# A change to a kernel

A Trainium2 kernel in Tile for eight cores. Each change is traced through the code before it is run; then its result is given, and at the end why.

## The inputs

From the reference program:

~~~python
kernel_name = 'mk_seq_postln_d1_jaxref_r4_5ff5ba'
~~~

The reference program's inputs, by name, type and shape, before any split over the cores:

~~~text
L0_attn_x: bfloat16 [4, 1024, 512]
L0_attn_wq: bfloat16 [512, 512]
L0_attn_bq: bfloat16 [512]
L0_attn_wk: bfloat16 [512, 512]
L0_attn_bk: bfloat16 [512]
L0_attn_wv: bfloat16 [512, 512]
L0_attn_bv: bfloat16 [512]
L0_attn_wo: bfloat16 [512, 512]
L0_attn_bo: bfloat16 [512]
L0_ffn_gate_w: bfloat16 [8, 512]
L0_ffn_w_gate: bfloat16 [8, 256, 512]
L0_ffn_w_up: bfloat16 [8, 256, 512]
L0_ffn_w_down: bfloat16 [8, 512, 256]
L0_ffn_sh_gate: bfloat16 [512, 512]
L0_ffn_sh_up: bfloat16 [512, 512]
L0_ffn_sh_down: bfloat16 [512, 512]
L0_ffn_se_gate_w: bfloat16 [1, 512]
~~~

## The kernel

This version passes the check below.

~~~python
import struct
import concourse.bass as bass
import concourse.tile as tile
from concourse import mybir
from concourse.kernels.custom_comms.mesh import tile_mesh_allgather_device, tile_mesh_alltoall_device
BF = mybir.dt.bfloat16
F32 = mybir.dt.float32
ACT = mybir.ActivationFunctionType
OP = mybir.AluOpType
AX = mybir.AxisListType
S_C = 3.2
SHIFT0 = 10.0
SAFE_LO, SAFE_HI = 1e-30, 1e30
MINUS1X2 = struct.unpack("<f", b"\x80\xbf\x80\xbf")[0]
def input_shard_spec():
    return {
        "L0_attn_x": (("core_a", "core_b"), None, None),
        "L0_attn_wq": ("hbm", None),
        "L0_attn_wk": ("hbm", None),
        "L0_attn_wv": ("hbm", None),
        "L0_attn_bq": ("hbm",),
    }
def kernel(tc, ins, outs):
    nc = tc.nc
    out = outs[0]
    x = ins["L0_attn_x"][0]
    pid = nc.partition_id()
    half = pid % 2
    peer = pid // 2 * 2 + (1 - half)
    with (
        tc.sbuf_pool(name="w", bufs=1) as wp,
        tc.sbuf_pool(name="a", bufs=1) as ap_,
        tc.sbuf_pool(name="wk", bufs=2) as wk,
        tc.psum_pool(name="ps", bufs=2) as psS,
        tc.psum_pool(name="pm", bufs=2) as psM,
        tc.psum_pool(name="pv", bufs=1) as psV,
    ):
        with tc.block(name="main", schedule_with_timeline_sim=True):
            def mm():
                return psM.tile([128, 512], F32, name="mm", tag="mm")
            def loadT(name, src2d, k, rows):
                t = wp.tile([128, k, rows], BF, name=name)
                nc.sync.dma_start_transpose(out=t[:], in_=src2d)
                return t
            xT = ap_.tile([128, 4, 1024], BF, name="xT")
            x_own = x[bass.ds(half * 512, 512), :]
            x_oth = x[bass.ds((1 - half) * 512, 512), :]
            wqT = loadT("wqT", ins["L0_attn_wq"][:, :], 4, 256)
            nc.sync.dma_start_transpose(out=xT[:, :, 0:512], in_=x_oth)
            wkT = loadT("wkT", ins["L0_attn_wk"][:, :], 4, 256)
            nc.sync.dma_start_transpose(out=xT[:, :, 512:1024], in_=x_own)
            wvT = loadT("wvT", ins["L0_attn_wv"][:, :], 4, 256)
            woT = wp.tile([128, 4, 512], BF, name="woT")
            wo = ins["L0_attn_wo"]
            nc.sync.dma_start_transpose(out=woT[:, 0:2, :], in_=wo[:, bass.ds(half * 256, 256)])
            nc.sync.dma_start_transpose(out=woT[:, 2:4, :], in_=wo[:, bass.ds((1 - half) * 256, 256)])
            shgT = loadT("shgT", ins["L0_ffn_sh_gate"][:, :], 4, 512)
            shuT = loadT("shuT", ins["L0_ffn_sh_up"][:, :], 4, 512)
            shdT = loadT("shdT", ins["L0_ffn_sh_down"][:, :], 4, 512)
            wgT = loadT("wgT", ins["L0_ffn_w_gate"][:, :, :].flatten_outer_dims(), 4, 2048)
            wuT = loadT("wuT", ins["L0_ffn_w_up"][:, :, :].flatten_outer_dims(), 4, 2048)
            wdT = loadT("wdT", ins["L0_ffn_w_down"][:, :, :].flatten_outer_dims(), 2, 4096)
            bqT = wp.tile([128, 2], BF, name="bqT")
            bvT = wp.tile([128, 4], BF, name="bvT")
            bv = ins["L0_attn_bv"]
            with nc.allow_non_contiguous_dma(reason="bias vectors"):
                nc.gpsimd.dma_start(out=bqT[:], in_=ins["L0_attn_bq"][:].rearrange("(j p) -> p j", p=128))
                for i, h0 in ((0, half), (2, 1 - half)):
                    nc.gpsimd.dma_start(out=bvT[:, i:i + 2],
                                        in_=bv[bass.ds(h0 * 256, 256)].rearrange("(j p) -> p j", p=128))
            bo = wp.tile([1, 512], BF, name="bo")
            nc.gpsimd.dma_start(out=bo[:], in_=ins["L0_attn_bo"][:].rearrange("(o c) -> o c", o=1))
            g9 = wp.tile([9, 512], BF, name="g9")
            nc.gpsimd.dma_start(out=g9[0:8, :], in_=ins["L0_ffn_gate_w"][:, :])
            nc.gpsimd.dma_start(out=g9[8:9, :], in_=ins["L0_ffn_se_gate_w"][:, :])
            xres = ap_.tile([128, 4, 512], BF, name="xres")
            nc.sync.dma_start(out=xres[:], in_=x_own.rearrange("(j p) c -> p j c", p=128))
            wz = wp.tile([128, 512], BF, name="wz")
            nc.vector.memset(wz[:], 0.0)
            pw = mm()
            for _ in range(16):
                nc.tensor.matmul(pw[:], lhsT=wz[:, 0:128], rhs=wz[:], start=True, stop=True)
            QA = ap_.tile([128, 2, 1024], BF, name="QA")
            QB = ap_.tile([128, 2, 1024], BF, name="QB")
            KA = ap_.tile([128, 2, 1024], BF, name="KA")
            KB = ap_.tile([128, 2, 1024], BF, name="KB")
            V = ap_.tile([128, 8, 8, 33], BF, name="V")
            warm = wp.tile([128, 1], F32, name="warm")
            nc.vector.memset(warm[:], 0.0)
            nc.scalar.activation(out=warm[:], in_=warm[:], func=ACT.Exp)
            mhalf = wp.tile([128, 1], F32, name="mhalf")
            nc.vector.memset(mhalf[:], -0.5)
            E = wp.tile([128, 128], BF, name="E")
            nc.vector.memset(E[:], 0.0)
            for src, dst in ((0, 32), (64, 96), (32, 0), (96, 64)):
                nc.vector.memset(E[src:src + 32, dst:dst + 1], S_C * S_C / 256.0)
            nc.vector.memset(V[:, :, :, 32:33], 1.0)
            for j0, j1 in ((0, 1), (1, 2)):
                for t, eng in ((KA, nc.vector), (KB, nc.gpsimd)):
                    for r in (32, 96):
                        eng.memset(t[r:r + 1, j0:j1, :].bitcast(F32), MINUS1X2)
            onesq = wp.tile([128, 128], BF, name="onesq")
            nc.vector.memset(onesq[:], 1.0)
            ones1 = wp.tile([1, 128], BF, name="ones1")
            nc.vector.memset(ones1[:], 1.0)
            identf = wp.tile([128, 128], F32, name="identf")
            ident = wp.tile([128, 128], BF, name="ident")
            nc.gpsimd.memset(identf[:], 0.0)
            nc.gpsimd.affine_select(out=identf[:], in_=identf[:], compare_op=OP.not_equal,
                                    fill=1.0, base=0, pattern=[[-1, 128]], channel_multiplier=1)
            nc.vector.tensor_copy(ident[:], identf[:])
            RS = 1.0 / 32.0 ** 0.5
            bqs = wp.tile([128, 2], F32, name="bqs")
            nc.vector.tensor_scalar(out=bqs[:], in0=bqT[:], scalar1=RS, scalar2=None, op0=OP.mult)
            ksum = ap_.tile([128, 4, 2], F32, name="ksum")
            kneg = ap_.tile([128, 4], F32, name="kneg")
            kss = ap_.tile([128, 4], F32, name="kss")
            Ejs, qsqs = {}, {}
            def k_proj(j):
                kr = wk.tile([128, 1024], BF, name="kraw")
                for hh in range(2):
                    p = mm()
                    for c in range(4):
                        nc.tensor.matmul(p[:], lhsT=wkT[:, c, j * 128:(j + 1) * 128],
                                         rhs=xT[:, c, hh * 512:(hh + 1) * 512],
                                         start=(c == 0), stop=(c == 3))
                    nc.scalar.activation(out=kr[:, hh * 512:(hh + 1) * 512], in_=p[:], func=ACT.Identity,
                                         accum_out=ksum[:, j, hh:hh + 1])
                nc.vector.tensor_scalar(out=kneg[:, j:j + 1], in0=ksum[:, j, 0:1], scalar1=ksum[:, j, 1:2],
                                        scalar2=-1.0 / 1024, op0=OP.add, op1=OP.mult)
                sqj = wk.tile([128, 256], BF, name="sqj")
                nc.scalar.activation(out=sqj[:], in_=kr[:, 0:256], func=ACT.Square,
                                     bias=kneg[:, j:j + 1], accum_out=kss[:, j:j + 1])
                Ej = wk.tile([128, 128], BF, name="Ej")
                nc.vector.tensor_scalar(out=Ej[:], in0=E[:], scalar1=kss[:, j:j + 1], scalar2=None, op0=OP.mult)
                for eng, dst, do, so in ((nc.vector, KA, 0, 0), (nc.vector, KA, 64, 64),
                                         (nc.vector, KB, 0, 32), (nc.vector, KB, 64, 96)):
                    eng.tensor_scalar(out=dst[do:do + 32, j, :], in0=kr[so:so + 32, :],
                                      scalar1=kneg[so:so + 32, j:j + 1], scalar2=None, op0=OP.add)
                Ejs[j] = Ej
            def k_shift(j, hh):
                p2 = mm()
                nc.tensor.matmul(p2[:], lhsT=Ejs[j][:], rhs=qsqs.pop((j, hh))[:], start=True, stop=True)
                sh = wk.tile([128, 512], F32, name="sh")
                nc.vector.tensor_scalar(out=sh[:].bitcast(mybir.dt.int32), in0=p2[:].bitcast(mybir.dt.int32),
                                        scalar1=0.5, scalar2=float(0x1FBD1DF5), op0=OP.mult, op1=OP.add)
                for dst, do, so in ((QA, 32, 32), (QA, 96, 96), (QB, 32, 0), (QB, 96, 64)):
                    nc.vector.tensor_scalar(out=dst[do:do + 1, j, hh * 512:(hh + 1) * 512], in0=sh[so:so + 1, :], scalar1=SHIFT0,
                                            scalar2=None, op0=OP.add)
            def q_proj(j, hh):
                p = mm()
                cols = slice(hh * 512, (hh + 1) * 512)
                for c in range(4):
                    nc.tensor.matmul(p[:], lhsT=wqT[:, c, j * 128:(j + 1) * 128], rhs=xT[:, c, cols],
                                     start=(c == 0), stop=(c == 3))
                qr = wk.tile([128, 512], BF, name="qraw", bufs=4)
                nc.scalar.activation(out=qr[:], in_=p[:], func=ACT.Identity, bias=bqs[:, j:j + 1], scale=RS)
                qsq = wk.tile([128, 512], BF, name="qsq", bufs=4)
                nc.vector.tensor_tensor(out=qsq[:], in0=qr[:], in1=qr[:], op=OP.mult)
                qsqs[j, hh] = qsq
                for dst, do, so in ((QA, 0, 0), (QA, 64, 64), (QB, 0, 32), (QB, 64, 96)):
                    nc.gpsimd.tensor_copy(dst[do:do + 32, j, cols], qr[so:so + 32, :])
            def v_proj(i, eng):
                p = mm()
                for k in range(2):
                    kt = 2 * i + k
                    for c in range(4):
                        nc.tensor.matmul(p[:, k * 256:(k + 1) * 256], lhsT=xT[:, c, kt * 128:(kt + 1) * 128],
                                         rhs=wvT[:, c, :], start=(c == 0 and k == 0), stop=(c == 3),
                                         skip_group_check=True)
                src_ = p[:].rearrange("p (k h d) -> p k h d", d=32, k=2)
                if eng == "act":
                    nc.scalar.copy(V[:, 2 * i:2 * i + 2, :, 0:32], src_)
                else:
                    nc.vector.tensor_copy(V[:, 2 * i:2 * i + 2, :, 0:32], src_)
            xresb = xres
            gT = wp.tile([128, 4, 9], BF, name="gT")
            def late_setup():
                p = mm()
                for c in range(4):
                    nc.tensor.matmul(p[:], lhsT=bvT[:, c:c + 1].to_broadcast([128, 128]), rhs=woT[:, c, :],
                                     start=(c == 0), stop=False)
                nc.tensor.matmul(p[:], lhsT=ones1[:], rhs=bo[:], start=False, stop=True)
                bob = ap_.tile([128, 512], F32, name="bob")
                nc.vector.tensor_copy(bob[:], p[:])
                for j in range(4):
                    nc.gpsimd.tensor_tensor(out=xresb[:, j, :], in0=xres[:, j, :], in1=bob[:], op=OP.add)
                pg = psM.tile([128, 4, 16], BF, name="pg", tag="mm")
                for c in range(4):
                    nc.tensor.transpose(pg[:, c, 0:9], g9[:, c * 128:(c + 1) * 128], ident[0:9, 0:9])
                nc.vector.tensor_copy(gT[:], pg[:, :, 0:9])
            of = out[:, :, :].flatten_outer_dims().rearrange("(r q p) c -> p q r c", q=4, p=128)
            ctxs = {}
            pending = []
            pvs = {}
            rcs = ap_.tile([128, 8, 8], F32, name="rcs")
            snd = [ap_.tile([128, 8, 256], BF, name="snd%d" % i) for i in range(2)]
            rcv = [ap_.tile([128, 8, 256], BF, name="rcv%d" % i) for i in range(2)]
            for t in snd:
                nc.gpsimd.memset(t[:].bitcast(F32), 0.0)
            for i, t in enumerate((woT, shgT, shuT, shdT, wgT, wuT, wdT)):
                nc.gpsimd.tensor_copy(rcv[0][:, 0, i:i + 1], t[:, 1, 0:1])
            def a_qk(pt, j, ab):
                QX, KX = ((QA, KA), (QB, KB))[ab]
                q0 = (pt % 2) * 512 + (pt // 2) * 128
                Ps = []
                for kh in range(2):
                    s = psS.tile([128, 2, 4, 128], F32, name="s", tag="s")
                    for k4 in range(4):
                        kt = kh * 4 + k4
                        for hd in range(2):
                            nc.tensor.matmul(
                                s[:, hd, k4, :],
                                lhsT=KX[64 * hd:64 * hd + 33, j, kt * 128:(kt + 1) * 128],
                                rhs=QX[64 * hd:64 * hd + 33, j, q0:q0 + 128],
                                start=True, stop=True)
                    P = wk.tile([128, 2, 4, 128], BF, name="P", bufs=6)
                    nc.scalar.activation(out=P[:], in_=s[:], func=ACT.Exp)
                    Ps.append(P)
                pending.append((pt, j, ab, Ps))
            def a_pv():
                pt, j, ab, Ps = pending.pop(0)
                if j == 0 and ab == 0:
                    pvs[0] = psV.tile([128, 8, 33], F32, name="pvacc", tag="pvacc")
                pv = pvs[0]
                for kh in range(2):
                    for hd in range(2):
                        head = 4 * j + ab + 2 * hd
                        for k4 in range(4):
                            kt = kh * 4 + k4
                            nc.tensor.matmul(pv[:, head, :], lhsT=Ps[kh][:, hd, k4, :],
                                             rhs=V[:, kt, head, :],
                                             start=(j == 0 and ab == 0 and kh == 0 and hd == 0 and k4 == 0),
                                             stop=(kt == 7), skip_group_check=True)
                if j == 1 and ab == 1:
                    c = pt // 2
                    rc = rcs[:, pt, :]
                    nc.vector.reciprocal(rc, pv[:, :, 32])
                    if pt % 2 == 0:
                        dst = snd[c % 2][:, bass.ds(peer, 1), :].rearrange("p o (h d) -> p (o h) d", d=32)
                    else:
                        ctxs[c] = wk.tile([128, 512], BF, name="ctx", bufs=3)
                        dst = ctxs[c][:, 0:256].rearrange("p (h d) -> p h d", d=32)
                    nc.vector.tensor_tensor(out=dst, in0=pv[:, :, 0:32],
                                            in1=rc.unsqueeze(2).to_broadcast([128, 8, 32]), op=OP.mult)
                    if pt % 2 == 0:
                        tile_mesh_alltoall_device(tc, rcv[c % 2][:], snd[c % 2][:],
                                                  replica_groups=[list(range(8))])
            def layernorm(dst, src, parts=1):
                st = wk.tile([128, nc.vector.BN_STATS_DIM], F32, name="st")
                nc.vector.bn_stats(out=st[:], in_=src)
                mv = wk.tile([128, nc.vector.BN_AGGR_DIM], F32, name="mv")
                nc.vector.bn_aggr(out=mv[:], in_=st[:])
                rs = wk.tile([128, 1], F32, name="rs")
                nc.vector.tensor_scalar(out=rs[:], in0=mv[:, 1:2], scalar1=1e-5, scalar2=None, op0=OP.add)
                nc.gpsimd.tensor_tensor(out=rs[:], in0=rs[:], in1=mhalf[:], op=OP.pow)
                w = 512 // parts
                for i in range(parts):
                    nc.vector.tensor_scalar(out=dst[:, i * w:(i + 1) * w], in0=src[:, i * w:(i + 1) * w],
                                            scalar1=mv[:, 0:1], scalar2=rs[:],
                                            op0=OP.subtract, op1=OP.mult)
            def transpose4(src):
                pt = psM.tile([128, 4, 128], BF, name="pt", tag="mm")
                for c in range(4):
                    nc.tensor.transpose(pt[:, c, :], src[:, c * 128:(c + 1) * 128], ident[:])
                t = wk.tile([128, 4, 128], BF, name="tT", bufs=4)
                nc.vector.tensor_copy(t[:], pt[:])
                return t
            def ffn_head(q, st):
                ctx = ctxs.pop(q)
                nc.vector.tensor_copy(ctx[:, 256:512].unsqueeze(1), rcv[q % 2][:, bass.ds(peer, 1), :])
                cT = transpose4(ctx[:])
                yield
                po = mm()
                for c in range(4):
                    nc.tensor.matmul(po[:], lhsT=cT[:, c, :], rhs=woT[:, c, :], start=(c == 0), stop=(c == 3))
                x1 = wk.tile([128, 512], F32, name="x1")
                nc.vector.tensor_tensor(out=x1[:], in0=po[:], in1=xresb[:, q, :], op=OP.add)
                x2 = wk.tile([128, 512], BF, name="x2")
                layernorm(x2[:], x1[:])
                yield
                x2T = transpose4(x2[:])
                yield
                pr = mm()
                for c in range(4):
                    nc.tensor.matmul(pr[:, 0:9], lhsT=x2T[:, c, :], rhs=gT[:, c, :], start=(c == 0), stop=(c == 3))
                sc = wk.tile([128, 9], F32, name="sc")
                nc.vector.tensor_copy(sc[:], pr[:, 0:9])
                top = wk.tile([128, 8], F32, name="top")
                nc.vector.max(top[:], sc[:, 0:8])
                nm = wk.tile([128, 1], F32, name="nm")
                nc.vector.tensor_scalar(out=nm[:], in0=top[:, 0:1], scalar1=-1.0, scalar2=None, op0=OP.mult)
                ex = wk.tile([128, 8], F32, name="ex")
                nc.scalar.activation(out=ex[:], in_=sc[:, 0:8], func=ACT.Exp, bias=nm[:])
                sg = wk.tile([128, 1], F32, name="sg")
                nc.scalar.activation(out=sg[:], in_=sc[:, 8:9], func=ACT.Tanh, scale=0.5)
                exm = wk.tile([128, 8], F32, name="exm")
                ssum = wk.tile([128, 1], F32, name="ssum")
                nc.vector.scalar_tensor_tensor(out=exm[:], in0=sc[:, 0:8], scalar=top[:, 1:2], in1=ex[:],
                                               op0=OP.is_ge, op1=OP.mult, accum_out=ssum[:])
                nc.vector.reciprocal(ssum[:], ssum[:])
                comb = wk.tile([128, 9], BF, name="comb")
                nc.vector.tensor_scalar(out=comb[:, 0:8], in0=exm[:], scalar1=ssum[:], scalar2=0.5,
                                        op0=OP.mult, op1=OP.mult)
                nc.vector.tensor_scalar(out=comb[:, 8:9], in0=sg[:], scalar1=0.25, scalar2=0.25,
                                        op0=OP.mult, op1=OP.add)
                st["x2"], st["x2T"], st["comb"] = x2, x2T, comb
                yield
                combB = wk.tile([128, 9, 128], BF, name="combB")
                for g0, n in ((5, 4), (1, 4), (0, 1)):
                    pb = mm()
                    for e in range(n):
                        nc.tensor.matmul(pb[:, e * 128:(e + 1) * 128],
                                         lhsT=comb[:, g0 + e:g0 + e + 1].to_broadcast([128, 128]),
                                         rhs=ident[:], start=(e == 0), stop=(e == n - 1), skip_group_check=True)
                    nc.vector.tensor_copy(combB[:, g0:g0 + n, :],
                                          pb[:, 0:n * 128].rearrange("p (e t) -> p e t", t=128))
                st["combB"] = combB
            def ffn_groups(q, st):
                x2T, combB = st["x2T"], st["combB"]
                y = psV.tile([128, 512], F32, name="y", tag="y")
                groups = [(8, 0), (8, 1)] + [(e, 0) for e in range(7, -1, -1)]
                hs = []
                def down(i, last):
                    e, k, h = hs[i]
                    for ht in range(2):
                        rhs = wdT[:, ht, e * 512:(e + 1) * 512] if e < 8 else shdT[:, 2 * k + ht, :]
                        nc.tensor.matmul(y[:], lhsT=h[:, ht, :], rhs=rhs,
                                         start=(i == 0 and ht == 0 and not tail), stop=(last and ht == 1))
                tail = q == 3
                lag = 2 if tail else 1
                if tail:
                    nc.tensor.matmul(y[:], lhsT=ident[:], rhs=st["x2"][:], start=True, stop=False)
                for i, (e, k) in enumerate(groups):
                    if i % 2 and (tail or (q == 2 and i >= 3)):
                        gu2 = psS.tile([128, 2, 2, 2, 128], F32, name="gu2", tag="s")
                        gu = gu2[:, 0]
                    else:
                        gu = psM.tile([128, 2, 2, 128], F32, name="gu", tag="mm")
                    for w, src in enumerate((wgT, wuT) if e < 8 else (shgT, shuT)):
                        base = e * 256 if e < 8 else k * 256
                        for ht in range(2):
                            for c in range(4):
                                nc.tensor.matmul(gu[:, w, ht, :],
                                                 lhsT=src[:, c, base + ht * 128: base + (ht + 1) * 128],
                                                 rhs=x2T[:, c, :], start=(w == 0 and c == 0 and ht == 0),
                                                 stop=(c == 3), skip_group_check=True)
                    th = wk.tile([128, 2, 128], BF, name="th", bufs=3)
                    nc.scalar.activation(out=th[:], in_=gu[:, 0], func=ACT.Tanh, scale=0.5)
                    a = wk.tile([128, 2, 128], BF, name="a_", bufs=3)
                    nc.vector.scalar_tensor_tensor(out=a[:], in0=th[:], scalar=1.0, in1=gu[:, 0],
                                                   op0=OP.add, op1=OP.mult)
                    b = wk.tile([128, 2, 128], BF, name="b_", bufs=3)
                    nc.vector.tensor_tensor(out=b[:], in0=a[:], in1=gu[:, 1], op=OP.mult)
                    h = wk.tile([128, 2, 128], BF, name="h_", bufs=3)
                    nc.vector.tensor_tensor(out=h[:], in0=b[:],
                                            in1=combB[:, e:e + 1, :].to_broadcast([128, 2, 128]), op=OP.mult)
                    hs.append((e, k, h))
                    if i >= lag:
                        down(i - lag, False)
                    yield
                for i in range(len(groups) - lag, len(groups)):
                    down(i, i == len(groups) - 1)
                mine = wk.tile([128, 512], BF, name="mine")
                if tail:
                    layernorm(mine[:], y[:], parts=2)
                else:
                    z = wk.tile([128, 512], F32, name="z")
                    nc.vector.tensor_tensor(out=z[:], in0=y[:], in1=st["x2"][:], op=OP.add)
                    layernorm(mine[:], z[:])
                parts = 2 if tail else 1
                w = 512 // parts
                every = wk.tile([128, parts, 8, w], BF, name="every")
                with tc.collective(replica_groups=[list(range(8))], shared_outs=[every[:]], sems=parts) as cc:
                    for i in range(parts):
                        cc.remote_dma_broadcast_einops(every[:, i], mine[:, i * w:(i + 1) * w],
                                                       remote_sem=cc.sems[i], repeat="R p f -> S p R f")
                    for i in range(parts):
                        cc.wait_inc(cc.sems[i], 16, acquire=[every[:, i]])
                for i in range(parts):
                    nc.sync.dma_start(out=of[:, q, :, i * w:(i + 1) * w], in_=every[:, i])
            def V2(*ks):
                for i in ks:
                    v_proj(i, "act" if i % 2 else "dve")
            astep = [0]
            def A():
                n = astep[0]
                if n >= 32:
                    if pending:
                        a_pv()
                    return False
                astep[0] += 1
                pt, r = divmod(n, 4)
                a_qk(pt, r // 2, r % 2)
                return True
            q_proj(0, 0)
            q_proj(1, 0)
            k_proj(0)
            k_shift(0, 0)
            k_proj(1)
            A()
            V2(0, 1)
            k_shift(1, 0)
            A()
            V2(2, 3)
            A()
            q_proj(0, 1)
            q_proj(1, 1)
            a_pv()
            A()
            a_pv()
            k_shift(0, 1)
            k_shift(1, 1)
            a_pv()
            for _ in range(5):
                A()
                a_pv()
            late_setup()
            def check_rows():
                ok1 = ap_.tile([128, 64], F32, name="ok1")
                okc = ap_.tile([128, 1], F32, name="okc")
                r = rcs[:].rearrange("p q h -> p (q h)")
                nc.vector.tensor_scalar(out=ok1[:], in0=r, scalar1=SAFE_LO, scalar2=None, op0=OP.is_ge)
                nc.vector.scalar_tensor_tensor(out=ok1[:], in0=r, scalar=SAFE_HI, in1=ok1[:],
                                               op0=OP.is_le, op1=OP.mult, accum_out=okc[:])
                okb = ap_.tile([128, 1], BF, name="okb")
                nc.vector.tensor_scalar(out=okb[:], in0=okc[:], scalar1=63.5, scalar2=None, op0=OP.is_ge)
                p = mm()
                nc.tensor.matmul(p[:, 0:1], lhsT=onesq[:], rhs=okb[:], start=True, stop=True)
                oks = ap_.tile([128, 16], BF, name="oks")
                nc.vector.tensor_scalar(out=oks[:], in0=p[:, 0:1].to_broadcast([128, 16]), scalar1=127.5,
                                        scalar2=None, op0=OP.is_ge)
                oka = ap_.tile([128, 8, 16], BF, name="oka")
                tile_mesh_allgather_device(tc, oka[:], oks[:], "R p f -> S p R f",
                                           replica_groups=[list(range(8))])
                okf = ap_.tile([1, 1], F32, name="okf")
                nc.vector.reduce_sum(out=okf[:], in_=oka[0:1, :, 0], axis=AX.X)
                oki = ap_.tile([1, 1], mybir.dt.int32, name="oki")
                nc.vector.tensor_copy(oki[:], okf[:])
                return oki
            sts = [{} for _ in range(4)]
            heads = [ffn_head(q, sts[q]) for q in range(4)]
            groups = [ffn_groups(q, sts[q]) for q in range(4)]
            def go(gens):
                while gens:
                    try:
                        next(gens[0])
                        return True
                    except StopIteration:
                        gens.pop(0)
                        return True
                return False
            hq, gq, gopen = [], [], 0
            credit = 0.0
            n = 0
            oki = None
            while len(groups) or gq or hq:
                step = astep[0]
                more = A()
                if n >= 1 and n % 8 == 1 and heads:
                    hq.append(heads.pop(0))
                if go(hq) is False and len(sts) and len(heads) + len(groups) < 8:
                    pass
                credit += 1.3
                if n % 8 == 7 and groups and n > 0:
                    gq.append(groups.pop(0))
                if credit >= 1 and gq:
                    go(gq)
                    credit -= 1
                if pending and (len(pending) > 1 or not more):
                    a_pv()
                while credit >= 1 and gq:
                    go(gq)
                    credit -= 1
                if not gq:
                    credit = min(credit, 1.0)
                n += 1
                if not more and not pending and oki is None:
                    oki = check_rows()
        nok = nc.values_load(oki[0:1, 0:1], min_val=0, max_val=8)
        with tc.If(nok < 8):
            for t in (QA, QB):
                for r in (32, 96):
                    nc.vector.memset(t[r:r + 1, :, :], 0.0)
            for q in range(8):
                for j in range(2):
                    for ab, (QX, KX) in enumerate(((QA, KA), (QB, KB))):
                        sel = wk.tile([128, 128], BF, name="sel")
                        nc.vector.memset(sel[:], 0.0)
                        for hd in range(2):
                            mx = wk.tile([128, 2], F32, name="mx")
                            for kh in range(2):
                                p = mm()
                                nc.tensor.matmul(p[:], lhsT=QX[64 * hd:64 * hd + 33, j, q * 128:(q + 1) * 128],
                                                 rhs=KX[64 * hd:64 * hd + 33, j, kh * 512:(kh + 1) * 512],
                                                 start=True, stop=True)
                                nc.vector.reduce_max(out=mx[:, kh:kh + 1], in_=p[:], axis=AX.X)
                            col = 64 * hd + 32
                            nc.vector.tensor_tensor(out=sel[:, col:col + 1], in0=mx[:, 0:1], in1=mx[:, 1:2],
                                                    op=OP.max)
                        p = mm()
                        nc.tensor.matmul(p[:, 0:128], lhsT=sel[:], rhs=ident[:], start=True, stop=True)
                        for r in (32, 96):
                            nc.vector.tensor_copy(QX[r:r + 1, j, q * 128:(q + 1) * 128], p[r:r + 1, 0:128])
            for q in range(4):
                for n in range(8):
                    a_qk(2 * q + n // 4, n // 2 % 2, n % 2)
                    a_pv()
                st = {}
                for _ in ffn_head(q, st):
                    pass
                for _ in ffn_groups(q, st):
                    pass
~~~

## The check

Each version is built for the chip and then run in the instruction-level simulator with its race detector on. The run must end, and the outputs must be finite and agree with the reference within bounds. A version can fail by a data race, a semaphore race, a deadlock, NaN or inf, wrong values, a read of memory that it has not written, or a refusal by the build. The simulator fills memory that was never written with NaN and refuses most reads of bytes that still belong to an earlier tile. Tile gives a tile its slot at its first write; tiles of one tag take their slots in the order in which the code first writes them, while other ready work may be reordered; a deadlock over slots is found when the kernel is built. The race detector takes semaphore waits and drains, with what follows from them, as order. Queue order serves between TensorE's matmuls and transposes, except in the row-tile case below; on another engine it does not order a compute instruction's write after an earlier compute instruction's read, whatever the distance. It also counts as data races, when nothing orders them, two engines on one PSUM bank and 32-partition quadrant, reads included; two matmuls from different row tiles of one tiling mode into one bank and quadrant; and two Pool instructions in which different Q7 cores both read or both write the same 16 partitions, the cores being counted from each operand's start partition. A wait on an engine's compute instruction covers its earlier compute instructions. Most reads of SBUF or PSUM bytes last written under another tensor's name are refused, padding included.

## Change 1, to the kernel above

~~~diff
--- before.py
+++ after.py
@@ -10,6 +10,7 @@
 AX = mybir.AxisListType
 S_C = 3.2
 SHIFT0 = 10.0
+CAP = 64
 SAFE_LO, SAFE_HI = 1e-30, 1e30
 MINUS1X2 = struct.unpack("<f", b"\x80\xbf\x80\xbf")[0]
 def input_shard_spec():
@@ -101,14 +102,20 @@
                         eng.memset(t[r:r + 1, j0:j1, :].bitcast(F32), MINUS1X2)
             onesq = wp.tile([128, 128], BF, name="onesq")
             nc.vector.memset(onesq[:], 1.0)
+            ltri = wp.tile([128, 128], BF, name="ltri")
+            nc.gpsimd.memset(ltri[:], 1.0)
+            nc.gpsimd.affine_select(out=ltri[:], in_=ltri[:], compare_op=OP.is_ge,
+                                    fill=0.0, base=0, pattern=[[1, 128]], channel_multiplier=-1)
+            iotaf = wp.tile([128, CAP], F32, name="iotaf")
+            nc.gpsimd.iota(iotaf[:], pattern=[[1, CAP]], base=1, channel_multiplier=0,
+                           allow_small_or_imprecise_dtypes=True)
+            keys = ap_.tile([128, 4, 8], F32, name="keys")
             ones1 = wp.tile([1, 128], BF, name="ones1")
             nc.vector.memset(ones1[:], 1.0)
-            identf = wp.tile([128, 128], F32, name="identf")
             ident = wp.tile([128, 128], BF, name="ident")
-            nc.gpsimd.memset(identf[:], 0.0)
-            nc.gpsimd.affine_select(out=identf[:], in_=identf[:], compare_op=OP.not_equal,
+            nc.gpsimd.memset(ident[:], 0.0)
+            nc.gpsimd.affine_select(out=ident[:], in_=ident[:], compare_op=OP.not_equal,
                                     fill=1.0, base=0, pattern=[[-1, 128]], channel_multiplier=1)
-            nc.vector.tensor_copy(ident[:], identf[:])
             RS = 1.0 / 32.0 ** 0.5
             bqs = wp.tile([128, 2], F32, name="bqs")
             nc.vector.tensor_scalar(out=bqs[:], in0=bqT[:], scalar1=RS, scalar2=None, op0=OP.mult)
@@ -141,7 +148,7 @@
             def k_shift(j, hh):
                 p2 = mm()
                 nc.tensor.matmul(p2[:], lhsT=Ejs[j][:], rhs=qsqs.pop((j, hh))[:], start=True, stop=True)
-                sh = wk.tile([128, 512], F32, name="sh")
+                sh = wk.tile([128, 512], F32, name="sh", bufs=4)
                 nc.vector.tensor_scalar(out=sh[:].bitcast(mybir.dt.int32), in0=p2[:].bitcast(mybir.dt.int32),
                                         scalar1=0.5, scalar2=float(0x1FBD1DF5), op0=OP.mult, op1=OP.add)
                 for dst, do, so in ((QA, 32, 32), (QA, 96, 96), (QB, 32, 0), (QB, 96, 64)):
@@ -175,6 +182,7 @@
                     nc.vector.tensor_copy(V[:, 2 * i:2 * i + 2, :, 0:32], src_)
             xresb = xres
             gT = wp.tile([128, 4, 9], BF, name="gT")
+            gTs = wp.tile([128, 4, 9], BF, name="gTs")
             def late_setup():
                 p = mm()
                 for c in range(4):
@@ -189,6 +197,10 @@
                 for c in range(4):
                     nc.tensor.transpose(pg[:, c, 0:9], g9[:, c * 128:(c + 1) * 128], ident[0:9, 0:9])
                 nc.vector.tensor_copy(gT[:], pg[:, :, 0:9])
+                nc.vector.tensor_copy(gTs[:], pg[:, :, 0:9])
+                for a, b in ((0, 1), (1, 0)):
+                    nc.vector.tensor_copy(gTs[:, :, 0:8].rearrange("p c (k t) -> p c k t", t=2)[:, :, :, a],
+                                          pg[:, :, 0:8].rearrange("p c (k t) -> p c k t", t=2)[:, :, :, b])
             of = out[:, :, :].flatten_outer_dims().rearrange("(r q p) c -> p q r c", q=4, p=128)
             ctxs = {}
             pending = []
@@ -266,7 +278,19 @@
                 t = wk.tile([128, 4, 128], BF, name="tT", bufs=4)
                 nc.vector.tensor_copy(t[:], pt[:])
                 return t
-            def ffn_head(q, st):
+            def send(q, mine):
+                parts = 2 if q == 3 else 1
+                w = 512 // parts
+                every = wk.tile([128, parts, 8, w], BF, name="every")
+                with tc.collective(replica_groups=[list(range(8))], shared_outs=[every[:]], sems=parts) as cc:
+                    for i in range(parts):
+                        cc.remote_dma_broadcast_einops(every[:, i], mine[:, i * w:(i + 1) * w],
+                                                       remote_sem=cc.sems[i], repeat="R p f -> S p R f")
+                    for i in range(parts):
+                        cc.wait_inc(cc.sems[i], 16, acquire=[every[:, i]])
+                for i in range(parts):
+                    nc.sync.dma_start(out=of[:, q, :, i * w:(i + 1) * w], in_=every[:, i])
+            def ffn_head(q, st, sparse):
                 ctx = ctxs.pop(q)
                 nc.vector.tensor_copy(ctx[:, 256:512].unsqueeze(1), rcv[q % 2][:, bass.ds(peer, 1), :])
                 cT = transpose4(ctx[:])
@@ -276,14 +300,15 @@
                     nc.tensor.matmul(po[:], lhsT=cT[:, c, :], rhs=woT[:, c, :], start=(c == 0), stop=(c == 3))
                 x1 = wk.tile([128, 512], F32, name="x1")
                 nc.vector.tensor_tensor(out=x1[:], in0=po[:], in1=xresb[:, q, :], op=OP.add)
-                x2 = wk.tile([128, 512], BF, name="x2")
+                x2 = wk.tile([128, 512], BF, name="x2", bufs=3)
                 layernorm(x2[:], x1[:])
                 yield
                 x2T = transpose4(x2[:])
                 yield
+                gw = gTs if sparse and q % 2 else gT
                 pr = mm()
                 for c in range(4):
-                    nc.tensor.matmul(pr[:, 0:9], lhsT=x2T[:, c, :], rhs=gT[:, c, :], start=(c == 0), stop=(c == 3))
+                    nc.tensor.matmul(pr[:, 0:9], lhsT=x2T[:, c, :], rhs=gw[:, c, :], start=(c == 0), stop=(c == 3))
                 sc = wk.tile([128, 9], F32, name="sc")
                 nc.vector.tensor_copy(sc[:], pr[:, 0:9])
                 top = wk.tile([128, 8], F32, name="top")
@@ -305,8 +330,39 @@
                 nc.vector.tensor_scalar(out=comb[:, 8:9], in0=sg[:], scalar1=0.25, scalar2=0.25,
                                         op0=OP.mult, op1=OP.add)
                 st["x2"], st["x2T"], st["comb"] = x2, x2T, comb
+                combB = wk.tile([128, 9, 128], BF, name="combB")
+                st["combB"] = combB
+                if sparse:
+                    mask = wk.tile([128, 8], BF, name="mask")
+                    nc.vector.tensor_scalar(out=mask[:], in0=sc[:, 0:8], scalar1=top[:, 1:2], scalar2=None,
+                                            op0=OP.is_ge)
+                    pp = mm()
+                    nc.tensor.matmul(pp[:, 0:8], lhsT=ltri[:], rhs=mask[:], start=True, stop=False,
+                                     skip_group_check=True)
+                    nc.tensor.matmul(pp[:, 128:256], lhsT=comb[:, 8:9].to_broadcast([128, 128]),
+                                     rhs=ident[:], start=False, stop=True, skip_group_check=True)
+                    nc.vector.tensor_tensor(out=keys[:, q, :], in0=pp[:, 0:8], in1=mask[:], op=OP.mult)
+                    nc.vector.tensor_copy(combB[:, 8, :], pp[:, 128:256])
+                    yield
+                    G = wk.tile([128, 512], BF, name="G", tag="qsq", bufs=4)
+                    Gv = G[:].rearrange("p (e s) -> p e s", s=CAP)
+                    nc.vector.tensor_tensor(out=Gv, in0=iotaf[:].unsqueeze(1).to_broadcast([128, 8, CAP]),
+                                            in1=keys[:, q, :].unsqueeze(2).to_broadcast([128, 8, CAP]),
+                                            op=OP.is_equal)
+                    Gw = wk.tile([128, 512], BF, name="Gw", tag="qsq", bufs=4)
+                    nc.vector.tensor_tensor(out=Gw[:].rearrange("p (e s) -> p e s", s=CAP), in0=Gv,
+                                            in1=comb[:, 0:8].unsqueeze(2).to_broadcast([128, 8, CAP]),
+                                            op=OP.mult)
+                    st["G"] = G
+                    yield
+                    pt = psM.tile([128, 4, 128], BF, name="pt", tag="mm")
+                    for c in range(4):
+                        nc.tensor.transpose(pt[:, c, :], Gw[:, c * 128:(c + 1) * 128], ident[:])
+                    S = wk.tile([128, 512], BF, name="S", tag="qraw", bufs=4)
+                    nc.vector.tensor_copy(S[:], pt[:].rearrange("p a b -> p (a b)"))
+                    st["S"] = S
+                    return
                 yield
-                combB = wk.tile([128, 9, 128], BF, name="combB")
                 for g0, n in ((5, 4), (1, 4), (0, 1)):
                     pb = mm()
                     for e in range(n):
@@ -315,7 +371,6 @@
                                          rhs=ident[:], start=(e == 0), stop=(e == n - 1), skip_group_check=True)
                     nc.vector.tensor_copy(combB[:, g0:g0 + n, :],
                                           pb[:, 0:n * 128].rearrange("p (e t) -> p e t", t=128))
-                st["combB"] = combB
             def ffn_groups(q, st):
                 x2T, combB = st["x2T"], st["combB"]
                 y = psV.tile([128, 512], F32, name="y", tag="y")
@@ -368,17 +423,99 @@
                     z = wk.tile([128, 512], F32, name="z")
                     nc.vector.tensor_tensor(out=z[:], in0=y[:], in1=st["x2"][:], op=OP.add)
                     layernorm(mine[:], z[:])
-                parts = 2 if tail else 1
-                w = 512 // parts
-                every = wk.tile([128, parts, 8, w], BF, name="every")
-                with tc.collective(replica_groups=[list(range(8))], shared_outs=[every[:]], sems=parts) as cc:
-                    for i in range(parts):
-                        cc.remote_dma_broadcast_einops(every[:, i], mine[:, i * w:(i + 1) * w],
-                                                       remote_sem=cc.sems[i], repeat="R p f -> S p R f")
-                    for i in range(parts):
-                        cc.wait_inc(cc.sems[i], 16, acquire=[every[:, i]])
-                for i in range(parts):
-                    nc.sync.dma_start(out=of[:, q, :, i * w:(i + 1) * w], in_=every[:, i])
+                send(q, mine)
+            def glu(src, base, rhs, gu):
+                for w in range(2):
+                    for ht in range(2):
+                        for c in range(4):
+                            nc.tensor.matmul(gu[:, w, ht, :],
+                                             lhsT=src[w][:, c, base + ht * 128: base + (ht + 1) * 128],
+                                             rhs=rhs(c), start=(w == 0 and c == 0 and ht == 0),
+                                             stop=(c == 3), skip_group_check=True)
+                th = wk.tile([128, 2, 128], BF, name="th", bufs=3)
+                nc.scalar.activation(out=th[:], in_=gu[:, 0], func=ACT.Tanh, scale=0.5)
+                a = wk.tile([128, 2, 128], BF, name="a_", bufs=3)
+                nc.vector.scalar_tensor_tensor(out=a[:], in0=th[:], scalar=1.0, in1=gu[:, 0],
+                                               op0=OP.add, op1=OP.mult)
+                b = wk.tile([128, 2, 128], BF, name="b_", bufs=3)
+                nc.vector.tensor_tensor(out=b[:], in0=a[:], in1=gu[:, 1], op=OP.mult)
+                return b
+            def shared(q, st):
+                hs = []
+                for k in range(2):
+                    gu = psM.tile([128, 2, 2, 128], F32, name="gu", tag="mm")
+                    b = glu((shgT, shuT), k * 256, lambda c: st["x2T"][:, c, :], gu)
+                    h = wk.tile([128, 2, 128], BF, name="h_", bufs=3)
+                    nc.vector.tensor_tensor(out=h[:], in0=b[:],
+                                            in1=st["combB"][:, 8:9, :].to_broadcast([128, 2, 128]), op=OP.mult)
+                    hs.append(h)
+                    yield
+                y = psV.tile([128, 512], F32, name="y", tag="y")
+                for i in range(4):
+                    nc.tensor.matmul(y[:], lhsT=hs[i // 2][:, i % 2, :], rhs=shdT[:, i, :],
+                                     start=(i == 0), stop=(i == 3))
+                z = wk.tile([128, 512], F32, name="z", tag="sh", bufs=4)
+                nc.vector.tensor_tensor(out=z[:], in0=y[:], in1=st["x2"][:], op=OP.add)
+                st["z"] = z
+            def routed(p):
+                s0, s1 = sts[2 * p], sts[2 * p + 1]
+                G0 = s0["G"][:].rearrange("p (k t s) -> p k t s", t=2, s=CAP)
+                G1 = s1["G"][:].rearrange("p (k t s) -> p k t s", t=2, s=CAP)
+                xg = xT
+                for c in range(4):
+                    ps = psS.tile([128, 2, 512], F32, name="xgp", tag="s")
+                    for b in range(2):
+                        o = ps[:, b, :].rearrange("p (k t h s) -> p k t h s", k=2, t=2, s=CAP)
+                        for i, (x2, G, j, t, h) in enumerate(
+                                ((s0["x2"], G0, 0, 0, 0), (s0["x2"], G0, 1, 1, 1),
+                                 (s1["x2"], G1, 0, 1, 0), (s1["x2"], G1, 1, 0, 1))):
+                            nc.tensor.matmul(o[:, :, t, h, :], lhsT=x2[:, c * 128:(c + 1) * 128],
+                                             rhs=G[:, 2 * b:2 * b + 2, j, :], start=(i == 0), stop=(i == 3),
+                                             skip_group_check=True)
+                    src = ps[:].rearrange("p a b -> p (a b)")
+                    if c % 2:
+                        nc.vector.tensor_copy(xg[:, c, :], src)
+                    else:
+                        nc.scalar.copy(xg[:, c, :], src)
+                    yield
+                yb = [wqT, wkT, wvT, wk.tile([128, 1024], BF, name="yb", tag="kraw")]
+                yb = [t[:].rearrange("p c f -> p (c f)") if i < 3 else t[:] for i, t in enumerate(yb)]
+                Y = [[yb[2 * r + k // 2][:, (k % 2) * 512:(k % 2 + 1) * 512] for k in range(4)]
+                     for r in range(2)]
+                hs = {}
+                def down(e):
+                    h = hs.pop(e)
+                    y = psV.tile([128, 512], F32, name="y", tag="y")
+                    for ht in range(2):
+                        nc.tensor.matmul(y[:], lhsT=h[:, ht, :], rhs=wdT[:, ht, e * 512:(e + 1) * 512],
+                                         start=(ht == 0), stop=(ht == 1))
+                    r = e % 2
+                    nc.scalar.copy(Y[r][e // 2][0:64, :], y[0:64, :])
+                    nc.vector.tensor_copy(Y[1 - r][e // 2][64:128, :], y[64:128, :])
+                for e in range(8):
+                    if p == 1 and e % 2:
+                        gu2 = psS.tile([128, 2, 2, 2, 128], F32, name="gu2", tag="s")
+                        gu = gu2[:, 0]
+                    else:
+                        gu = psM.tile([128, 2, 2, 128], F32, name="gu", tag="mm")
+                    hs[e] = glu((wgT, wuT), e * 256, lambda c: xg[:, c, e * 128:(e + 1) * 128], gu)
+                    if e > 0:
+                        down(e - 1)
+                    yield
+                down(7)
+                yield
+                ps = psS.tile([128, 2, 512], F32, name="cmb", tag="s")
+                for r in range(2):
+                    for k in range(4):
+                        nc.tensor.matmul(ps[:, r, :], lhsT=sts[2 * p + r]["S"][:, k * 128:(k + 1) * 128],
+                                         rhs=Y[r][k], start=(k == 0), stop=(k == 3))
+                for r in range(2):
+                    q = 2 * p + r
+                    z = sts[q]["z"]
+                    nc.vector.tensor_tensor(out=z[:], in0=ps[:, r, :], in1=z[:], op=OP.add)
+                    mine = wk.tile([128, 512], BF, name="mine")
+                    layernorm(mine[:], z[:], parts=2 if q == 3 else 1)
+                    send(q, mine)
             def V2(*ks):
                 for i in ks:
                     v_proj(i, "act" if i % 2 else "dve")
@@ -423,8 +560,14 @@
                 nc.vector.tensor_scalar(out=ok1[:], in0=r, scalar1=SAFE_LO, scalar2=None, op0=OP.is_ge)
                 nc.vector.scalar_tensor_tensor(out=ok1[:], in0=r, scalar=SAFE_HI, in1=ok1[:],
                                                op0=OP.is_le, op1=OP.mult, accum_out=okc[:])
+                okk = ap_.tile([128, 32], F32, name="okk")
+                okd = ap_.tile([128, 1], F32, name="okd")
+                nc.vector.tensor_scalar(out=okk[:], in0=keys[:].rearrange("p q e -> p (q e)"),
+                                        scalar1=CAP + 0.5, scalar2=None, op0=OP.is_le)
+                nc.vector.reduce_sum(out=okd[:], in_=okk[:], axis=AX.X)
+                nc.vector.tensor_tensor(out=okd[:], in0=okd[:], in1=okc[:], op=OP.add)
                 okb = ap_.tile([128, 1], BF, name="okb")
-                nc.vector.tensor_scalar(out=okb[:], in0=okc[:], scalar1=63.5, scalar2=None, op0=OP.is_ge)
+                nc.vector.tensor_scalar(out=okb[:], in0=okd[:], scalar1=95.5, scalar2=None, op0=OP.is_ge)
                 p = mm()
                 nc.tensor.matmul(p[:, 0:1], lhsT=onesq[:], rhs=okb[:], start=True, stop=True)
                 oks = ap_.tile([128, 16], BF, name="oks")
@@ -439,8 +582,11 @@
                 nc.vector.tensor_copy(oki[:], okf[:])
                 return oki
             sts = [{} for _ in range(4)]
-            heads = [ffn_head(q, sts[q]) for q in range(4)]
-            groups = [ffn_groups(q, sts[q]) for q in range(4)]
+            def chunk(q):
+                yield from ffn_head(q, sts[q], True)
+                yield
+                yield from shared(q, sts[q])
+            cq, rq = [], []
             def go(gens):
                 while gens:
                     try:
@@ -448,35 +594,26 @@
                         return True
                     except StopIteration:
                         gens.pop(0)
-                        return True
                 return False
-            hq, gq, gopen = [], [], 0
-            credit = 0.0
             n = 0
             oki = None
-            while len(groups) or gq or hq:
-                step = astep[0]
+            while True:
                 more = A()
-                if n >= 1 and n % 8 == 1 and heads:
-                    hq.append(heads.pop(0))
-                if go(hq) is False and len(sts) and len(heads) + len(groups) < 8:
-                    pass
-                credit += 1.3
-                if n % 8 == 7 and groups and n > 0:
-                    gq.append(groups.pop(0))
-                if credit >= 1 and gq:
-                    go(gq)
-                    credit -= 1
+                if n % 8 == 1 and n // 8 < 4:
+                    cq.append(chunk(n // 8))
+                go(cq)
+                if n == 16 or (n > 26 and not cq and n // 8 >= 3 and not rq and n < 1000):
+                    rq.append(routed(0 if n == 16 else 1))
+                    if n > 16:
+                        n = 1000
+                go(rq)
                 if pending and (len(pending) > 1 or not more):
                     a_pv()
-                while credit >= 1 and gq:
-                    go(gq)
-                    credit -= 1
-                if not gq:
-                    credit = min(credit, 1.0)
                 n += 1
-                if not more and not pending and oki is None:
+                if n > 1000 and oki is None:
                     oki = check_rows()
+                if n > 1000 and not rq:
+                    break
         nok = nc.values_load(oki[0:1, 0:1], min_val=0, max_val=8)
         with tc.If(nok < 8):
             for t in (QA, QB):
@@ -507,7 +644,7 @@
                     a_qk(2 * q + n // 4, n // 2 % 2, n % 2)
                     a_pv()
                 st = {}
-                for _ in ffn_head(q, st):
+                for _ in ffn_head(q, st, False):
                     pass
                 for _ in ffn_groups(q, st):
                     pass
~~~

### Trace

1. Hunks in order.
 - `CAP = 64`.
 - New tiles `ltri`, `iotaf` (wp) and `keys` (ap_). `identf` goes, and `ident` is built in bf16 on Pool.
 - `sh` gets bufs=4.
 - `gTs`, a pair-swapped gate weight, is filled in `late_setup`.
 - `send` is factored out. `x2` gets bufs=3.
 - `ffn_head` gains a sparse branch: mask, prefix count `pp`, `G`/`Gw` on tag qsq, `S` on tag qraw.
 - New `glu`, `shared` (z on tag sh) and `routed` (xT as xg; wqT, wkT, wvT and a kraw tile as Y).
 - `check_rows` adds a key test. The driver loop is rewritten. The fallback passes `False`.

2. SBUF in bytes, small tiles padded to 32.
 - wp: three 2048 + four 4096 + three 16384 = 71680; bqT, bvT 64; bo, g9, wz 3072; warm, mhalf 64; E, onesq, ones1, ident 1024; bqs 32; gT 96; ltri, iotaf 512; gTs 96. Total 76640.
 - ap_: xT 8192, xres 4096, Q/K 16384, V 4224, ksum/kneg/kss 96, bob 2048, rcs 256, snd/rcv 16384, keys 128, ok tiles 832. Total 52640.
 - wk: kraw 4096, sqj 1024, Ej 512, sh 8192, qraw 4096, qsq 4096, P 12288, ctx 3072, st/mv/rs 192, tT 4096, x1 4096, x2 3072, small head tiles 576, mask included, combB 4608, th/a_/b_/h_ 6144, z 4096, mine 2048, every 16384, sel 512, mx 64. Those sum to 83264.
 - Total 212544. The Trainium skill's SBUF page gives 224 − 16 = about 208 KiB usable. About 300 bytes remain, and keeping the 512 of `identf` would have exceeded it. Any hidden buffer in the mesh helpers is not printed. On the printed tiles it fits, narrowly.

3. PSUM: psS has 2 slots of 2 banks, psM 2, psV y and pvacc 1 each, 8 in all. `xgp` and `cmb` are [128,2,512] F32, two banks under tag s. No growth.

4. Is the loop index safe? Before the loop A runs 9 times and a_pv 8 times. At trip n, A issues step 9+n and a_pv pops 8+n. Chunk q starts at n = 8q+1, after PV through step 8q+8, and `ctxs[q]` is set at step 8q+7, so it exists. Step 31 issues at n=22 and is popped inside A at n=23, before chunk 3 at n=25.

5. Chunk 1: cT n=9, po 10, x2T 11, keys 12, G 13, S 14, shared 15 and 16, z at 17. `go` no longer returns after a pop, so chunk 2 begins in that same trip. `routed(0)` starts at n=16 with both G set. It gathers at 16–19, runs experts at 20–27, `down(7)` at 28, and combines at 29, when `z` of q=1 exists. Chunk 3 ends at n=33, rq is empty, `routed(1)` is appended and n becomes 1000. `check_rows` follows at 1001, after every `keys[:, q, :]` is written. The loop breaks once rq drains. No index or key error.

6. Can a slot cycle form?
 - qsq: G0, Gw0, G1, Gw1 fill four slots. G2 is written at n=21, after the gathers reading G0 and G1 (n=19) in trace order.
 - qraw: the four S tiles follow four finished `qr`.
 - sh: four z after four `sh`.
 - x2: the fourth, at n=26, takes x2_0's slot, last read at n=19.
 - b_: at most b_e, one shared b and b_{e+1} are live, and bufs=3.
 - kraw: one yb per routed call, after both `kr`.
 - y: every tile is filled and read out before the next is traced.
 None waits on later work.

7. Is the prefix count right? affine_select keeps 1 where i − p >= 0, so `ltri[k,i]` = 1 for k <= i, and `pp[i,e]` counts selected tokens up to i. Times mask gives rank 1..n, or 0 when unselected. `iotaf` runs 1..64, so 0 matches nothing and rank 65 or above matches nothing. The latter is caught by `scalar1=CAP + 0.5`; 32 keys + 64 rows = 96 against `95.5`. An overflow therefore goes to the dense fallback.

8. Does the second `pp` matmul, `start=False`, read stale sums? The skill's PSUM page says a first_mm matmul clears has_written over the whole bank and quadrants. The preceding matmul does that, and columns 128:256 then overwrite. The same serves the gather: i=0 clears bank b, and i=1..3 land on disjoint columns.

9. Slot permutation. `gTs` swaps columns 2k and 2k+1, column 8 staying from the first copy. For odd chunks G index j=0 is expert 2k+1. The tuples (j,t,h) = (0,0,0), (1,1,1), (0,1,0), (1,0,1) place even experts as [chunk0 | chunk1] and odd ones as [chunk1 | chunk0]; the column is 512b+256k+128t+64h, that is e*128+64h. In `down`, even e puts y[0:64] in Y[0] and y[64:128] in Y[1]; odd e puts y[0:64] in Y[1] and y[64:128] in Y[0]. S rows 0:64 belong to index 2k: expert 2k for chunk 0, 2k+1 for chunk 1. Both agree, without moving partitions.

10. Scaling: glu gives (1+tanh)·g·u, twice silu·u; comb has the factor 0.5, carried through Gw and S. The shared path keeps 0.25(1+tanh). z = y + x2, then the routed sum is added. Empty slots have zero xg and yield finite zeros, so no NaN reaches Y. Rounding y to bf16 is small.

11. Are reused bytes safe? xT, wqT, wkT and wvT are the same tiles, overwritten after the projection matmuls; Tile tracks write-after-read on each. Y is fully written, 0:64 by ACT and 64:128 by DVE, for all k and r, before the combine. The fallback reads none of these; it uses QA, KA, V and `gT`.

12. Bank conflicts: ACT reads y partitions 0–63 while DVE reads 64–127, different quadrants of one bank, which the PSUM page measures as clean. In `cmb`, r=0 and r=1 are different banks. `pp` readers are traced after both matmuls of the bank and Tile serializes on the bank.

13. Operands: the narrow tiles in PSUM are transposes only, with even runs. `gTs` reads bf16 PSUM at step 2, legal at element alignment. Pool touches only SBUF; iota and affine_select start at partition 0, with Tile placing waits. `keys` has one PSUM input. combB is written only at row 8 in the sparse path and only row 8 is read there; the dense path writes all nine.

14. `send`: order is q=0, q=1, the check's allgather, q=2, q=3, identical on all cores; `every` and `mine` keep two slots, and `wait_inc` keeps its acquire.

15. Weighing: no fault is found. The riskiest access is the combine's read of Y in reused weight tiles, closed by the two copies in `down`. The main residue is SBUF headroom of about 300 bytes, then bf16 affine_select. The forecast is a pass.

Verdict before the run: it passes the check (chance of passing: 80 in 100).

### Result

The version passed the check.

## Why change 1 passed

A near version deadlocked:

~~~text
concourse.bass_interp.DeadlockException: Deadlock detected!
Tile z_2253 (needed by I-2254, InstTensorTensor from kernel.py::460) is waiting for a slot of tag 'sh' of pool 'wk' (bufs=2); all of that tag's slots are held by z_1272, z_1728.
Tile y_2286 (needed by I-2287, InstMatmult from kernel.py::491) is waiting for a slot of tag 'y' (without tag= or offset=, a tile's tag is its name) of pool 'pv' (bufs=1); all of that tag's slots are held by y_2248.
Tile b__2361 (needed by I-2362, InstTensorTensor from kernel.py::443) is waiting for a slot of tag 'b_' (without tag= or offset=, a tile's tag is its name) of pool 'wk' (bufs=3); all of that tag's slots are held by b__2242, b__2284, b__2327.
[cut]
~~~

From that version to this one (the hunks that bear on the fault; 3 others are left out):

~~~diff
--- before.py
+++ after.py
@@ -113,10 +113,8 @@
             ones1 = wp.tile([1, 128], BF, name="ones1")
             nc.vector.memset(ones1[:], 1.0)
-            identf = wp.tile([128, 128], F32, name="identf")
             ident = wp.tile([128, 128], BF, name="ident")
-            nc.gpsimd.memset(identf[:], 0.0)
-            nc.gpsimd.affine_select(out=identf[:], in_=identf[:], compare_op=OP.not_equal,
+            nc.gpsimd.memset(ident[:], 0.0)
+            nc.gpsimd.affine_select(out=ident[:], in_=ident[:], compare_op=OP.not_equal,
                                     fill=1.0, base=0, pattern=[[-1, 128]], channel_multiplier=1)
-            nc.vector.tensor_copy(ident[:], identf[:])
             RS = 1.0 / 32.0 ** 0.5
             bqs = wp.tile([128, 2], F32, name="bqs")
@@ -151,5 +149,5 @@
                 p2 = mm()
                 nc.tensor.matmul(p2[:], lhsT=Ejs[j][:], rhs=qsqs.pop((j, hh))[:], start=True, stop=True)
-                sh = wk.tile([128, 512], F32, name="sh")
+                sh = wk.tile([128, 512], F32, name="sh", bufs=4)
                 nc.vector.tensor_scalar(out=sh[:].bitcast(mybir.dt.int32), in0=p2[:].bitcast(mybir.dt.int32),
                                         scalar1=0.5, scalar2=float(0x1FBD1DF5), op0=OP.mult, op1=OP.add)
@@ -457,5 +455,5 @@
                     nc.tensor.matmul(y[:], lhsT=hs[i // 2][:, i % 2, :], rhs=shdT[:, i, :],
                                      start=(i == 0), stop=(i == 3))
-                z = wk.tile([128, 512], F32, name="z", tag="sh")
+                z = wk.tile([128, 512], F32, name="z", tag="sh", bufs=4)
                 nc.vector.tensor_tensor(out=z[:], in0=y[:], in1=st["x2"][:], op=OP.add)
                 st["z"] = z
~~~

The easiest place to break was the slot count of tag `sh`. By trip counts, chunks 0, 1 and 2 write `z` at n=9, 17 and 25. `routed(0)` reads the first two only in its combine at n=29, so three `z` tiles are live at once.

The near version had two slots, and its message shows the cycle. `z_1272` and `z_1728` hold both, and `z_2253` waits. The add I-2254 that would write `z_2253` is likely what keeps `y_2248` unread. `y` has one slot, so `y_2286`, likely that of `down(4)`, waits too. That leaves `b__2242` unread, and `b__2361`, likely expert 7's, finds all three `b_` slots taken. The combine that would free `z_1272` lies behind these. Tile's slot rule decides: tiles of one tag are first written in code order, so `y_2286` cannot go before `y_2248`.

`bufs=4` on both `sh` and `z` breaks the cycle at its start: the third `z` has its own slot, so `y` drains. Three would serve the `z` tiles, since the fourth comes at n=33, after the combine (not run).

The two extra slots cost 4096 bytes per partition. Building `ident` without `identf` saves 512. On the printed tiles the sum is 212608 of about 212,800 bytes; with `identf` it would be 213120.

On a chip. No chip run of this version is shown, and a pass in the simulator leaves that open.

The trace in hindsight. The forecast was right. Step 6 decided it, with "four z after four `sh`" in four slots. It did not observe that three `z` are live before the combine, and step 15 named Y as the riskiest access instead.

Step 2 is false in "small head tiles 576": `sc` is 36 bytes, padded to 64, so two slots take 128 and the group 640. "83264" becomes 83328 and "Total 212544" becomes 212608, leaving about 200.

Step 13 is false in "with even runs": `pg[:, c, 0:9]` has nine bf16 elements. The half-word zeroed after them is column 9, which nothing reads.

The pass settles the doubts over space and bf16 `affine_select` for build and simulator. Step 2 left the mesh helpers' buffers open, as they are not printed.

To carry over. When results are parked in a rotating tag until a later combine, count how many are written before the first is released. Check also whether a waiting write holds a single-slot PSUM tile that the combine's own inputs need.
